# A change to a kernel

A Trainium2 kernel in raw Bass. Each change is traced through the code before it is run; then its result is given, and at the end why.

## The kernel

This version passes the check below. Parts that the changes do not touch are left out, as marked.

~~~python
from contextlib import ExitStack
import concourse.bass as bass
from concourse import mybir
from concourse.alu_op_type import AluOpType as ALU
F32 = mybir.dt.float32
I32 = mybir.dt.int32
ACT = mybir.ActivationFunctionType
AX_X = mybir.AxisListType.X
P = 128
N = 50000
E = 50000
D = 128
MUL = 32
NB = 8
# ... lines 15 to 39 stand in the diff
            return ctx.enter_context(nc.sbuf_tensor(name, shape, dt))
        def psum(name, shape):
            return ctx.enter_context(nc.psum_tensor(name, shape, F32))
        def sem(name):
# ... lines 44 to 66 stand in the diff
        norm = sb("norm", [P, TILES])
        len_all = sb("len_all", [P, TILES])
        len_clip = sb("len_clip", [P, TILES])
        basis_all = sb("basis_all", [P, TILES, NB])
        index_now = sb("index_now", [P, 2, 2, G], I32)
        sender = sb("sender", [P, 2, G, D])
        basis = sb("basis", [P, 2, G * NB])
        dst_now = sb("dst_now", [P, 2, G])
# ... lines 75 to 81 left out
        rowf = sb("rowf", [P, 2, G])
        wts = sb("wts", [P, 2, G, D])
        mid = sb("mid", [P, 2, G, MIDW])
        proj = sb("proj", [P, 2, G, 3 * MUL])
# ... lines 86 to 104 stand in the diff
        ps_wts = psum("ps_wts", [P, G, D])
# ... lines 106 to 117 stand in the diff
        weights = sem("weights")
        zeroed = sem("zeroed")
        index_in = sem("index_in")
        pool_staged = sem("pool_staged")
        pool_passed = sem("pool_passed")
        gathered = [sem(f"gathered{b}") for b in range(2)]
        basis_staged = sem("basis_staged")
# ... lines 125 to 137 left out
        dve_step = sem("dve_step")
        dve_step_dot = sem("dve_step_dot")
        wts_ready = sem("wts_ready")
        mid_ready = sem("mid_ready")
        sum_ps = [sem(f"sum_ps{r}") for r in range(2)]
        sum_ready = [sem(f"sum_ready{r}") for r in range(2)]
# ... lines 144 to 160 stand in the diff
            a = a.unsqueeze(axis)
# ... lines 162 to 226 stand in the diff
                               base=0, pattern=[[-1, P]], channel_multiplier=1).then_inc(consts, 1)
            pool.affine_select(out=earlier[:, :], in_=earlier[:, :], compare_op=ALU.is_gt, fill=0.0,
                               base=0, pattern=[[-1, P]], channel_multiplier=1).then_inc(consts, 1)
            def stage(s, b, gathers=True, scatters=True, reused=True):
                if reused:
                    pool.wait_ge(gathered[b], 8 * G * ((min(s, UNITS) if isinstance(s, int) else s) - b))
                if scatters:
                    pool.wait_ge(rows_ready, s - LAG + 1)
# ... lines 235 to 242 stand in the diff
                if scatters:
                    pool.wait_ge(msg_ready, v + 1)
                pool.sem_inc(pool_passed, 1)
                for i in range(G):
                    if gathers:
                        pool.indirect_dma_start(sender[:, b, i, :], None, x,
# ... lines 249 to 264 stand in the diff
                        stage(s + 1, 1 - b, **following)
            pool.wait_ge(index_in, 1)
            stage(0, 0, scatters=False, reused=False)
# ... lines 268 to 306 stand in the diff
                pe.wait_ge(basis_staged, u + 1)
                if k >= 1:
                    pe.wait_ge(hid1_ready, u)
                pe.transpose(ps_hid[0:G * NB, 2, :], basis[:, b, :], ident[:, :]).then_inc(basisT_ps, 1)
                if k >= 1:
                    pe.wait_ge(same_ready, u)
                for i in range(G):
                    mm = pe.transpose(ps_dst[:, i, :], dst_now[:, b, i:i + 1].broadcast_to([P, P]), ident[:, :])
                mm.then_inc(dst_ps, 1)
# ... lines 316 to 318 left out
                for i in range(G):
                    mm = pe.transpose(ps_sT[:, P * i:P * (i + 1)], sender[:, b, i, :], ident[:, :])
                mm.then_inc(senderT_ps, 1)
            def hidden0(u, k):
                b = k % 2
                pe.wait_ge(basisT_ready, u + 1)
                for q in range(2):
                    mm = pe.matmul(ps_hid[:, q, :], mlp0[:, q, :], basisT[:, b, :], start=True, stop=True)
# ... lines 327 to 368 left out
            def unit(u, k, tail=False):
                if not tail:
                    turn(u, k)
                    hidden0(u, k)
                    project_up(u, k)
                    hidden1(u, k)
                if k >= 1:
                    sums(u - 1, k - 1, 0)
                if not tail:
                    radial(u, k)
                if k >= 1:
                    sums(u - 1, k - 1, 1)
                    project_out(u - 1, k - 1)
            for u in range(2):
                unit(u, u)
            with pe.Fori(1, UNITS // 2) as j:
                for k in range(2):
                    unit(2 * j + k, 4 + k)
            unit(UNITS, UNITS, tail=True)
# ... lines 388 to 402 stand in the diff
                rows = up_raw[MUL + c:MUL + c + 3 * (MUL - 1) + 1:3, MUL * (c + 1):MUL * (c + 2)]
                act.dma_start(rows, W_up1).then_inc(loaded, 16)
            for i in range(G):
                act.dma_start(mlp0[NB * i:NB * (i + 1), i // 2, HID * (i % 2):HID * (i % 2 + 1)], w0
                             ).then_inc(loaded, 16)
            for s in range(2):
                half = slice(HID * s, HID * (s + 1))
                act.dma_start(mlp1[half, half], w1).then_inc(loaded, 16)
                act.dma_start(mlp2[half, s, :], w2).then_inc(loaded, 16)
# ... lines 412 to 422 stand in the diff
            act.activation(basis_all[:, :, :], basis_all[:, :, :], ACT.Square, scale=float(NB - 1)
                           ).then_inc(act_pre, 1)
            act.wait_ge(act_pre, 2)
            act.activation(basis_all[:, :, :], basis_all[:, :, :], ACT.Exp, scale=-0.5).then_inc(act_pre, 1)
# ... lines 427 to 429 left out
            for k in range(4):
                for h in range(2):
                    rows = slice(MUL * k, MUL * (k + 1))
                    y = 3 ** 0.5 if k == 2 or (k == 0 and h == 1) else 1.0
                    mm = act.mul(outw[rows, h, :], out_raw[rows, h, :], by * y)
                mm.then_inc(weights, 1)
# ... lines 436 to 442 stand in the diff
                act.copy(sumT[:, b, 2 * r:2 * r + 2, :, :], ps_sum[r][:, :, :, :]).then_inc(sum_ready[r], 1)
            def msg_out(v, k):
                b = k % 2
                act.wait_ge(msg_ps, v + 1)
                if k >= 2:
                    for i in range(2, G):
                        act.wait_ge(scattered[b][i], 8 * (v - b))
                act.copy(msg[:, b, :, 0:MUL], ps_msg[:, :, 0:MUL])
                act.copy(msg[:, b, :, MUL:D].rearrange("p i (k c) -> p i c k", c=3),
                         ps_msg[:, :, MUL:D].rearrange("p i (c k) -> p i c k", c=3)).then_inc(msg_ready, 1)
            def unit(u, k, tail=False, last=False):
                b = k % 2
                if not tail:
                    act.wait_ge(basisT_ps, u + 1)
                    act.copy(basisT[:, b, :], ps_hid[0:G * NB, 2, :]).then_inc(basisT_ready, 1)
                    act.wait_ge(senderT_ps, u + 1)
                    act.copy(senderT[:, b, :], ps_sT[:, :]).then_inc(senderT_ready, 1)
                    if not last:
                        stage(u + 2, k)
                    act.wait_ge(hid0_ps, u + 1)
                    act.activation(hid0[:, b, :], ps_hid[:, 0:2, :].rearrange("p q e -> p (q e)"), ACT.Silu,
                                   bias=bias0[:, :]).then_inc(hid0_ready, 1)
                if not tail:
                    act.wait_ge(hid1_ps, u + 1)
                    act.activation(hid1[:, b, :], ps_hid[:, 2:4, :].rearrange("p q e -> p (q e)"), ACT.Silu,
                                   bias=bias1[:, :]).then_inc(hid1_ready, 1)
                if k >= 1:
# ... lines 470 to 521 stand in the diff
            dve.reciprocal(norm[:, :], norm[:, :]).then_inc(dve_pre, 1)
            dve.wait_ge(dve_pre, 7)
            dve.tensor_tensor(vec_all[:, :, :], vec_all[:, :, :], wide(norm[:, :], 2, 3), ALU.mult
                              ).then_inc(dve_pre, 1)
            dve.wait_ge(act_pre, 3)
            dve.tensor_tensor(basis_all[:, :, :], basis_all[:, :, :], wide(len_all[:, :], 2, NB), ALU.mult
                              ).then_inc(prepared, 1)
            dve.wait_ge(dve_pre, 8)
# ... lines 530 to 536 stand in the diff
                dve.tensor_tensor(same[:, b, :, :], ps_dst[:, :, :], wide(dst_col, 2, P), ALU.is_equal
                                  ).then_inc(same_ready, 1)
                dve.wait_ge(same_ready, u + 1)
                for i in range(G):
# ... lines 541 to 547 stand in the diff
                dve.wait_ge(dve_step, 5 * u + 3)
                dve.tensor_tensor(index[:, bass.ds(u + LAG, 1), 1, :].rearrange("p s i -> p (s i)"), rowf[:, b, :],
                                  dst_col, ALU.add).then_inc(rows_ready, 1)
            def products(u, k):
# ... lines 552 to 558 left out
                dve.tensor_tensor(w, ps_wts[:, :, :], wide(bias2[:, :], 1, G), ALU.add).then_inc(wts_ready, 1)
# ... lines 560 to 563 left out
                dve.tensor_tensor(md[:, :, 8 * MUL:9 * MUL], w[:, :, MUL:2 * MUL], s, ALU.mult
                                  ).then_inc(dve_step, 1)
                dve.tensor_tensor(pairs[:, :, 1:4, MUL:2 * MUL], v, wide(w[:, :, 2 * MUL:3 * MUL], 2, 3), ALU.mult)
                dve.wait_ge(dve_step, 5 * u + 5)
                dve.tensor_reduce(dot[:, b, :, :], pj.rearrange("p i c k -> p i k c"), AX_X, ALU.add
                                  ).then_inc(dve_step_dot, 1)
                dve.tensor_tensor(pairs[:, :, 1:4, 0:MUL], wide(md[:, :, 8 * MUL:9 * MUL], 2, 3), wide(y, 3, MUL),
                                  ALU.mult)
                dve.wait_ge(dve_step_dot, u + 1)
                dve.tensor_tensor(md[:, :, MUL:2 * MUL], w[:, :, 3 * MUL:D], dot[:, b, :, :], ALU.mult
                                  ).then_inc(mid_ready, 1)
# ... lines 575 to 619 stand in the diff
def kernel(**inputs):
    import numpy as _np
# ... lines 622 to 634 left out
~~~

## The check

Each version is built for the chip and then run in the instruction-level simulator with its race detector on. The run must end, and the outputs must be finite and agree with the reference within bounds. A version can fail by a data race, a semaphore race, a deadlock, NaN or inf, wrong values, a read of memory that it has not written, or a refusal by the build. The simulator fills memory that was never written with NaN and refuses most reads of bytes that still belong to an earlier tile. The race detector takes semaphore waits and drains, with what follows from them, as order. Queue order serves between TensorE's matmuls and transposes, except in the row-tile case below; on another engine it does not order a compute instruction's write after an earlier compute instruction's read, whatever the distance. It also counts as data races, when nothing orders them, two engines on one PSUM bank and 32-partition quadrant, reads included; two matmuls from different row tiles of one tiling mode into one bank and quadrant; and two Pool instructions in which different Q7 cores both read or both write the same 16 partitions, the cores being counted from each operand's start partition. A wait on an engine's compute instruction covers its earlier compute instructions. Most reads of SBUF or PSUM bytes last written under another tensor's name are refused, padding included.

## Change 1, to the kernel above

~~~diff
--- before.py
+++ after.py
@@ -15,25 +15,29 @@
 HID = 64
 AVG = 16.0
 EPS = 1e-5
-PITCH = -(-E // P)
-LAST = E - (P - 1) * PITCH
 G = 4
-UNITS = -(-PITCH // G)
-UNITS += UNITS % 2
+ROWE = G * P
+UNITS = -(-E // ROWE)
+FULL = E // ROWE
 TILES = UNITS * G
+PAIRS = UNITS // 2
 LAG = 4
-LONE = 10
+DELAY = 5
+SPARE = 3 * P
 MIDW = 9 * MUL
 ROWS = 13
 CHUNK = P * ROWS
 CHUNKS = N // CHUNK
 REST = N - CHUNKS * CHUNK
-ZCOLS = 2500
-PIECES = N * D // (P * ZCOLS)
-assert LONE % 2 == 0 and LAG % 2 == 0 and UNITS > LONE + LAG
-assert N * D % (P * ZCOLS) == 0 and PIECES % 2 == 0 and CHUNKS % 2 == 0 and REST <= P
+PIECE = 2500
+PIECES = N // PIECE
+ROUNDS = 3
+SSTEPS = 7 + 3 * ROUNDS
+RSQRT_BITS = float(0x5f3759df)
+assert UNITS % 2 == 0 and LAG % 2 == 0 and UNITS <= P and FULL == UNITS - 1 and FULL >= 96
+assert CHUNKS % 2 == 0 and N % PIECE == 0 and REST <= P
 def bass_gnn(nc, x, src, dst, edge_vec, edge_len, W_up0, W_up1, w0, b0, w1, b1, w2, b2, W_out0, W_out1, out):
-    acc = [nc.dram_tensor(f"acc{m}", (N + P, D), F32, kind="Internal").ap() for m in range(2)]
+    acc = nc.dram_tensor("acc", (N + SPARE, D), F32, kind="Internal").ap()
     ctx = ExitStack()
     with ctx:
         def sb(name, shape, dt=F32):
@@ -44,23 +48,47 @@
             return ctx.enter_context(nc.semaphore(name))
         ident = sb("ident", [P, P])
         earlier = sb("earlier", [P, P])
-        dump_row = sb("dump_row", [P, TILES], I32)
-        dump_rowf = sb("dump_rowf", [P, G])
-        zeros = sb("zeros", [P, ZCOLS])
+        dump_row = sb("dump_row", [P, 2], I32)
+        dump_rowf = sb("dump_rowf", [P, 2])
+        zeros = sb("zeros", [P, SPARE // P, D])
         centers = sb("centers", [P, NB])
         up_raw = sb("up_raw", [P, D])
         up = sb("up", [P, D])
         mlp0 = sb("mlp0", [G * NB, 2, 2 * HID])
         mlp1 = sb("mlp1", [2 * HID, 2 * HID])
         mlp2 = sb("mlp2", [2 * HID, 2, D])
+        start = sb("start", [HID, 2])
         bias0 = sb("bias0", [2 * HID, 1])
         bias1 = sb("bias1", [2 * HID, 1])
         bias2 = sb("bias2", [P, D])
         out_raw = sb("out_raw", [P, 2, 2 * MUL])
         outw = sb("outw", [P, 2, 2 * MUL])
-        src_all = sb("src_all", [P, TILES], I32)
-        dst_int = sb("dst_int", [P, TILES], I32)
-        dst_all = sb("dst_all", [P, TILES])
+        src_raw = sb("src_raw", [UNITS, G, P], I32)
+        dst_raw = sb("dst_raw", [UNITS, G, P], I32)
+        src_rawf = sb("src_rawf", [UNITS, G, P])
+        dst_rawf = sb("dst_rawf", [UNITS, G, P])
+        len_raw = sb("len_raw", [UNITS, G, P])
+        vec_raw = sb("vec_raw", [UNITS, G, P, 3])
+        low_raw = sb("low_raw", [UNITS, G])
+        high_raw = sb("high_raw", [UNITS, G])
+        low = sb("low", [1, UNITS, G])
+        high = sb("high", [1, UNITS, G])
+        meet = sb("meet", [1, TILES])
+        meet_too = sb("meet_too", [1, TILES])
+        piece_int = sb("piece_int", [1, UNITS], I32)
+        pieces = sb("pieces", [1, UNITS])
+        meet_unit = sb("meet_unit", [1, UNITS])
+        by_index = sb("by_index", [1, UNITS])
+        orders = sb("orders", [1, UNITS])
+        scatter_orders = sb("scatter_orders", [1, UNITS], I32)
+        least = [sb(f"least{k}", [1, 2 * P]) for k in range(2)]
+        final_int = sb("final_int", [1, UNITS], I32)
+        rising = sb("rising", [1, UNITS])
+        final = sb("final", [1, 1 + UNITS])
+        fresh = sb("fresh", [1, UNITS])
+        dense_orders = sb("dense_orders", [1, DELAY + UNITS], I32)
+        done_count = sb("done_count", [1, 2], I32)
+        dst_all = sb("dst_all", [P, UNITS, G])
         index = sb("index", [P, UNITS + LAG, 2, G], I32)
         vec_all = sb("vec_all", [P, TILES, 3])
         vec_sq = sb("vec_sq", [P, TILES, 3])
@@ -86,19 +114,16 @@
         dot = sb("dot", [P, 2, G, MUL])
         sumT = sb("sumT", [P, 2, G, 2, P])
         msg = sb("msg", [P, 2, G, D])
-        part0 = sb("part0", [P, 2, ROWS, D])
-        part1 = sb("part1", [P, 2, ROWS, D])
         total = sb("total", [P, 2, ROWS, D])
         normed = sb("normed", [P, 2, ROWS, D])
-        stats = sb("stats", [P, 2, ROWS, 6])
-        mean = sb("mean", [P, 2, ROWS])
-        half_gap = sb("half_gap", [P, 2, ROWS])
-        gap_sq = sb("gap_sq", [P, 2, ROWS])
-        var = sb("var", [P, 2, ROWS])
-        std = sb("std", [P, 2, ROWS])
-        rstd = sb("rstd", [P, 2, ROWS])
-        shift = sb("shift", [P, 2, ROWS])
-        eps = sb("eps", [P, 1])
+        stats = sb("stats", [P, ROWS, 6])
+        mean = sb("mean", [P, ROWS])
+        half_gap = sb("half_gap", [P, ROWS])
+        gap_sq = sb("gap_sq", [P, ROWS])
+        var = sb("var", [P, ROWS])
+        bits = sb("bits", [P, ROWS], I32)
+        rstd = sb("rstd", [P, ROWS])
+        shift = sb("shift", [P, ROWS])
         ps_hid = psum("ps_hid", [P, 4, P])
         ps_sT = psum("ps_sT", [P, G * P])
         ps_up = psum("ps_up", [P, G, D])
@@ -106,12 +131,21 @@
         ps_dst = psum("ps_dst", [P, G, P])
         ps_sum = [psum(f"ps_sum{r}", [P, 2, 2, P]) for r in range(2)]
         ps_msg = psum("ps_msg", [P, G, D])
+        ps_src, ps_len, ps_low, ps_high = ps_sT[:, :].rearrange("p (i e) -> p i e", i=G), ps_wts, ps_msg, ps_hid
+        ps_vec = [ps_up] + [a[:, :, :, :].rearrange("p i h e -> p (i h) e") for a in ps_sum]
         cleared = sem("cleared")
         consts = sem("consts")
         loaded = sem("loaded")
         edges_in = sem("edges_in")
-        acc_init = [[sem(f"acc_init{m}_{k}") for k in range(2)] for m in range(2)]
+        edges_f32 = sem("edges_f32")
+        tile_ends = sem("tile_ends")
+        planes = sem("planes")
+        ends_ps = sem("ends_ps")
+        act_planes = sem("act_planes")
+        acc_init = sem("acc_init")
         spare_rows = sem("spare_rows")
+        table_step = sem("table_step")
+        tables = sem("tables")
         dve_pre = sem("dve_pre")
         act_pre = sem("act_pre")
         prepared = sem("prepared")
@@ -144,17 +178,14 @@
         msg_ps = sem("msg_ps")
         msg_ready = sem("msg_ready")
         scattered = [[sem(f"scattered{b}_{i}") for i in range(G)] for b in range(2)]
-        parts_in = [sem(f"parts_in{b}") for b in range(2)]
-        total_ready = sem("total_ready")
+        total_in = [sem(f"total_in{b}") for b in range(2)]
         stat_step = sem("stat_step")
-        var_ready = sem("var_ready")
-        std_ready = sem("std_ready")
         shift_ready = sem("shift_ready")
         normed_ready = sem("normed_ready")
         stored = [sem(f"stored{b}") for b in range(2)]
         block = ctx.enter_context(nc.Block())
         WEIGHT_DMAS = 1 + 3 + G + 2 + 2 + 4 + 1 + 4
-        SPANS = [(0, 112), (112, 15)]
+        SPANS = [(0, 96), (96, FULL - 96)]
         def column(v):
             return v.rearrange("(k a) -> k a", a=1)
         def wide(a, axis, n):
@@ -162,65 +193,73 @@
             shape = list(a.shape)
             shape[axis] = n
             return a.broadcast_to(shape)
+        def turns(a, w):
+            return a.rearrange("p (j w) (q r) -> p w q j r", w=2, r=2)[:, w]
+        def row_tiles(a, w):
+            return a[:, 2 * w:2 * w + 2, 0:UNITS].rearrange("p q (j r) -> p q j r", r=2)
         @block.sync
         def _(sp):
             sp.wait_ge(zeroed, 1)
-            for m in range(2):
-                sp.dma_start(acc[m][N:N + P, :], zeros[:, 0:D]).then_inc(spare_rows, 16)
-            for m in (1, 0):
-                whole = acc[m][0:N, :].rearrange("n d -> (n d)")
-                for k in range(PIECES):
-                    piece = slice(k * P * ZCOLS, (k + 1) * P * ZCOLS)
-                    source = zeros[:, :] if m == 1 else x.rearrange("n d -> (n d)")[piece].rearrange(
-                        "(p f) -> p f", p=P)
-                    if k >= 2:
-                        sp.wait_ge(acc_init[m][k % 2], 16 * (k // 2))
-                    sp.dma_start(whole[piece].rearrange("(p f) -> p f", p=P), source
-                                 ).then_inc(acc_init[m][k % 2], 16)
-            for i in range(2, G):
+            sp.dma_start(acc[N:N + SPARE, :].rearrange("(p k) d -> p k d", p=P), zeros[:, :, :]).then_inc(spare_rows, 16)
+            for k in range(PIECES):
+                if k >= 1:
+                    sp.wait_ge(acc_init, 16 * k)
+                rows = slice(k * PIECE, (k + 1) * PIECE)
+                to, of = (a[rows, :].rearrange("n d -> (n d)").rearrange("(p f) -> p f", p=P) for a in (acc, x))
+                sp.dma_start(to, of).then_inc(acc_init, 16)
+            sp.wait_ge(acc_init, 16 * PIECES)
+            sp.wait_ge(tables, 1)
+            def load(h, b):
+                c = 2 * h + b
+                sp.wait_ge(normed_ready, c + 1)
+                sp.dma_start(total[:, b, :, :].rearrange("p r d -> p (r d)"),
+                             acc[bass.ds(c * CHUNK, CHUNK), :].rearrange("(p r) d -> p (r d)", p=P)
+                             ).then_inc(total_in[b], 16)
+            def landed(v, b):
+                for i in range(2, G):
+                    sp.wait_ge(scattered[b][i], 8 * (v - b) + 16)
+            with sp.Fori(0, PAIRS) as j:
                 for b in range(2):
-                    sp.wait_ge(scattered[b][i], 8 * UNITS)
-            def load(c, b, first):
-                if not first:
-                    sp.wait_ge(total_ready, c - 1)
-                for part, a in ((part0, acc[0]), (part1, acc[1])):
-                    sp.dma_start(part[:, b, :, :].rearrange("p r d -> p (r d)"),
-                                 a[bass.ds(c * CHUNK, CHUNK), :].rearrange("(p r) d -> p (r d)", p=P)
-                                 ).then_inc(parts_in[b], 16)
-            def store(c, b):
-                sp.wait_ge(normed_ready, c + 1)
-                sp.dma_start(out[bass.ds(c * CHUNK, CHUNK), :].rearrange("(p r) d -> p (r d)", p=P),
-                             normed[:, b, :, :].rearrange("p r d -> p (r d)")).then_inc(stored[b], 16)
-            load(0, 0, True)
-            load(1, 1, True)
-            with sp.Fori(0, CHUNKS // 2 - 1) as i:
+                    v = 2 * j + b
+                    order = sp.value_load(dense_orders[0:1, bass.ds(v + DELAY, 1)], min_val=0,
+                                          max_val=2 * CHUNKS - 2)
+                    for half in range(2):
+                        with sp.If((order // 2 if half else order) % 2):
+                            landed(v, b)
+                            load(order // 4, half)
+            for b in range(2):
+                landed(UNITS - 2 + b, b)
+            done = sp.value_load(done_count[0:1, 0:1], min_val=0, max_val=CHUNKS - 2)
+            with sp.If(done % 2):
+                load(done // 2, 1)
+            with sp.Fori((done + 1) // 2, CHUNKS // 2) as h:
                 for b in range(2):
-                    load(2 * i + 2 + b, b, False)
-                    store(2 * i + b, b)
-            sp.wait_ge(total_ready, CHUNKS - 1)
-            for part, a in ((part0, acc[0]), (part1, acc[1])):
-                sp.dma_start(part[0:REST, 0, 0, :], a[CHUNKS * CHUNK:N, :]).then_inc(parts_in[0], 16)
+                    load(h, b)
+            sp.wait_ge(normed_ready, CHUNKS + 1)
+            sp.dma_start(total[0:REST, 0, 0, :], acc[CHUNKS * CHUNK:N, :]).then_inc(total_in[0], 16)
             for b in range(2):
-                store(CHUNKS - 2 + b, b)
-            sp.wait_ge(normed_ready, CHUNKS + 1)
-            sp.dma_start(out[CHUNKS * CHUNK:N, :], normed[0:REST, 0, 0, :]).then_inc(stored[0], 16)
-            sp.wait_ge(stored[0], 16 * (CHUNKS // 2 + 1))
-            sp.wait_ge(stored[1], 16 * (CHUNKS // 2))
+                sp.wait_ge(stored[b], 16 * (CHUNKS // 2 + 2 - b))
         @block.gpsimd
         def _(pool):
-            pool.memset(src_all[:, :], 0).then_inc(cleared, 1)
-            pool.iota(dump_row[:, :], [[0, TILES]], base=N, channel_multiplier=1).then_inc(cleared, 1)
-            pool.memset(len_all[:, :], 0.0).then_inc(cleared, 1)
-            pool.memset(vec_all[:, :, :], 0.0).then_inc(cleared, 1)
+            pool.memset(src_raw[96:UNITS, :, :], 0).then_inc(cleared, 1)
+            pool.iota(dst_raw[96:UNITS, :, :], [[0, G], [1, P]], base=N + 2 * P, channel_multiplier=0).then_inc(cleared, 1)
+            pool.memset(len_raw[96:UNITS, :, :], 0.0).then_inc(cleared, 1)
+            pool.memset(vec_raw[96:UNITS, :, :, :], 0.0).then_inc(cleared, 1)
             pool.wait_ge(cleared, 4)
-            pool.tensor_copy(dst_int[:, :], dump_row[:, :]).then_inc(cleared, 1)
+            pool.iota(dump_row[:, :], [[P, 2]], base=N, channel_multiplier=1).then_inc(cleared, 1)
             for a in (up_raw[:, :], mlp0[:, :, :], mlp1[:, :], mlp2[:, :, :]):
                 pool.memset(a, 0.0)
             pool.memset(out_raw[:, :, :], 0.0).then_inc(consts, 1)
             for k in range(NB):
                 pool.memset(centers[:, k:k + 1], k / (NB - 1))
             pool.memset(ident[:, :], 0.0)
-            pool.memset(eps[:, :], EPS)
+            pool.iota(by_index[:, :], [[1, UNITS]], base=0, channel_multiplier=0,
+                      allow_small_or_imprecise_dtypes=True)
+            pool.memset(final[:, :], 0.0)
+            pool.memset(dense_orders[:, :], 0)
+            pool.memset(meet[:, :], 0.0)
+            for a in least:
+                pool.memset(a[:, :], float(N))
             pool.memset(earlier[:, :], 1.0).then_inc(consts, 1)
             pool.wait_ge(consts, 2)
             pool.affine_select(out=ident[:, :], in_=ident[:, :], compare_op=ALU.not_equal, fill=1.0,
@@ -235,8 +274,12 @@
                 first, last = (0 if gathers else 1), (2 if scatters else 1)
                 pool.tensor_copy(index_now[:, b, first:last, :], index[:, bass.ds(s, 1), first:last, :]
                                  .rearrange("p s a i -> p (s a) i")).then_inc(pool_staged, 1)
-            def step(s, b, gathers=True, scatters=True, reused=True, lone=False, begins=False, following=None):
+            def step(s, b, gathers=True, scatters=True, reused=True, loop=True, following=None):
                 v, c = s - LAG, (b + LAG) % 2
+                if scatters:
+                    order = pool.value_load(scatter_orders[0:1, bass.ds(v, 1)], min_val=0, max_val=4 * PIECES)
+                    pool.wait_ge(acc_init, 16 * (order // 4) + 16)
+                    meets = [order % 2] + (G - 1) * [(order // 2) % 2]
                 pool.wait_ge(pool_staged, s + 1)
                 if gathers and reused:
                     pool.wait_ge(senderT_ps, s - 1)
@@ -249,16 +292,20 @@
                                                 bass.IndirectOffsetOnAxis(ap=index_now[:, b, 0, i:i + 1], axis=0)
                                                 ).then_inc(gathered[b], 16)
                     if scatters:
-                        back = 1 if lone else 2
-                        if i >= back:
-                            pool.wait_ge(scattered[c][i - back], 8 * (v - c) + 16)
-                            pool.sem_inc(pool_passed, 1)
-                        elif not begins:
-                            pool.wait_ge(scattered[1 - c][G + i - back], 8 * (v - c) + 16 * c)
-                            pool.sem_inc(pool_passed, 1)
-                        m = 1 if lone else i % 2
-                        pool.indirect_dma_start(acc[m], bass.IndirectOffsetOnAxis(ap=index_now[:, b, 1, i:i + 1],
-                                                                                  axis=0),
+                        if i >= 1:
+                            before = scattered[c][i - 1], 8 * (v - c) + 16
+                        else:
+                            before = scattered[1 - c][G - 1], 8 * (v - c) + 16 * c
+                        if i >= 2:
+                            pool.wait_ge(scattered[c][i - 2], 8 * (v - c) + 16)
+                        elif loop:
+                            pool.wait_ge(scattered[1 - c][G - 2 + i], 8 * (v - c) + 16 * c)
+                        if loop:
+                            pool.wait_ge(before[0], before[1] - 16 + 16 * meets[i])
+                        elif i >= 1 or s > LAG:
+                            pool.wait_ge(*before)
+                        pool.sem_inc(pool_passed, 1)
+                        pool.indirect_dma_start(acc, bass.IndirectOffsetOnAxis(ap=index_now[:, b, 1, i:i + 1], axis=0),
                                                 msg[:, c, i, :], None, compute_op=ALU.add
                                                 ).then_inc(scattered[c][i], 16)
                     if i == 1 and following is not None:
@@ -268,39 +315,37 @@
             for s in range(LAG):
                 step(s, s % 2, scatters=False, reused=s >= 2,
                      following=dict(scatters=s + 1 >= LAG, reused=s + 1 >= 2))
-            for k in range(2):
-                pool.wait_ge(acc_init[1][k], 16 * PIECES // 2)
-            pool.wait_ge(spare_rows, 32)
-            step(LAG, 0, lone=True, begins=True, following={})
-            step(LAG + 1, 1, lone=True, following={})
-            with pool.Fori(LAG // 2 + 1, (LONE + LAG) // 2) as j:
-                for b in range(2):
-                    step(2 * j + b, b, lone=True, following={})
-            for k in range(2):
-                pool.wait_ge(acc_init[0][k], 16 * PIECES // 2)
-            with pool.Fori((LONE + LAG) // 2, UNITS // 2 - 1) as j:
+            pool.wait_ge(spare_rows, 16)
+            pool.wait_ge(tables, 1)
+            for s in range(LAG, LAG + 4):
+                step(s, s % 2, loop=False, following={})
+            with pool.Fori((LAG + 4) // 2, PAIRS - 1) as j:
                 for b in range(2):
                     step(2 * j + b, b, following={})
             for s in range(UNITS - 2, UNITS + LAG):
-                step(s, s % 2, gathers=s < UNITS,
+                step(s, s % 2, gathers=s < UNITS, loop=False,
                      following=dict(gathers=s + 1 < UNITS) if s + 1 < UNITS + LAG else None)
-            def add(c, k, rows=ROWS, parts=P):
-                b = k % 2
-                pool.wait_ge(parts_in[b], c * 16 + 32 - 16 * b)
-                if k >= 2:
-                    pool.wait_ge(normed_ready, c - 1)
-                pool.tensor_tensor(total[0:parts, b, 0:rows, :], part0[0:parts, b, 0:rows, :],
-                                   part1[0:parts, b, 0:rows, :], ALU.add).then_inc(total_ready, 1)
-            for c in range(2):
-                add(c, c)
-            with pool.Fori(1, CHUNKS // 2) as j:
-                for k in range(2):
-                    add(2 * j + k, 2 + k)
-            add(CHUNKS, CHUNKS, 1, REST)
         @block.tensor
         def _(pe):
             pe.wait_ge(consts, 4)
+            pe.wait_ge(edges_f32, 1)
+            pe.wait_ge(edges_in, 16 * 12)
+            for a, to in ((src_rawf, ps_src), (dst_rawf, ps_dst), (len_raw, ps_len)):
+                for q in range(G):
+                    mm = pe.transpose(to[:, q, 0:UNITS], a[:, q, :], ident[0:UNITS, 0:UNITS])
+                mm.then_inc(planes, 1)
+            for c, to in enumerate(ps_vec):
+                for q in range(G):
+                    mm = pe.transpose(to[:, q, 0:UNITS], vec_raw[:, q, :, c], ident[0:UNITS, 0:UNITS])
+                mm.then_inc(planes, 1)
+            pe.wait_ge(tile_ends, 2)
+            for a, to in ((low_raw, ps_low), (high_raw, ps_high)):
+                for q in range(G):
+                    mm = pe.transpose(to[0:1, q, 0:UNITS], a[:, q:q + 1], ident[0:UNITS, 0:UNITS])
+                mm.then_inc(ends_ps, 1)
             pe.wait_ge(weights, 5)
+            pe.wait_ge(act_planes, 4)
+            pe.wait_ge(prepared, 5)
             pe.wait_ge(loaded, 16 * WEIGHT_DMAS)
             def turn(u, k):
                 b = k % 2
@@ -388,15 +433,14 @@
         @block.scalar
         def _(act):
             act.wait_ge(cleared, 5)
-            for a, v, w in ((src_all, src, 1), (dst_int, dst, 1), (len_all, edge_len, 1), (vec_all, edge_vec, 3)):
+            for a, v, w in ((src_raw, src, 1), (dst_raw, dst, 1), (len_raw, edge_len, 1), (vec_raw, edge_vec, 3)):
                 flat = v if w == 1 else v.rearrange("e c -> (e c)")
-                to = a if w == 1 else a[:, :, :].rearrange("p t c -> p (t c)")
-                for p0, n in SPANS:
-                    act.dma_start(to[p0:p0 + n, 0:PITCH * w],
-                                 flat[p0 * PITCH * w:(p0 + n) * PITCH * w].rearrange("(p t) -> p t", p=n)
-                                 ).then_inc(edges_in, 16)
-                act.dma_start(to[P - 1:P, 0:LAST * w],
-                             flat[(P - 1) * PITCH * w:E * w].rearrange("(p t) -> p t", p=1)).then_inc(edges_in, 16)
+                to = a[:, :, :].rearrange("r q p -> r (q p)") if w == 1 else a[:, :, :, :].rearrange("r q p c -> r (q p c)")
+                for r0, n in SPANS:
+                    act.dma_start(to[r0:r0 + n, :], flat[r0 * ROWE * w:(r0 + n) * ROWE * w].rearrange("(r e) -> r e", r=n)
+                                  ).then_inc(edges_in, 16)
+                act.dma_start(to[FULL:UNITS, 0:(E - FULL * ROWE) * w],
+                              flat[FULL * ROWE * w:E * w].rearrange("(r e) -> r e", r=1)).then_inc(edges_in, 16)
             act.wait_ge(consts, 1)
             act.dma_start(up_raw[0:MUL, 0:MUL], W_up0).then_inc(loaded, 16)
             for c in range(3):
@@ -412,11 +456,20 @@
                 act.dma_start(bias0[half, :], column(b0)).then_inc(loaded, 16)
                 act.dma_start(bias1[half, :], column(b1)).then_inc(loaded, 16)
             act.dma_start(bias2[:, :], b2.partition_broadcast(P)).then_inc(loaded, 16)
+            for b in range(2):
+                act.dma_start(start[:, b:b + 1], column(b0)).then_inc(stored[b], 16)
             for h in range(2):
                 for k in range(2):
                     w = W_out0 if h == 0 and k == 0 else W_out1
                     act.dma_start(out_raw[2 * MUL * k:2 * MUL * (k + 1), h, MUL * k:MUL * (k + 1)], w
                                  ).then_inc(loaded, 16)
+            len_units = len_all[:, :].rearrange("p (v i) -> p v i", i=G)
+            vec_units = vec_all[:, :, :].rearrange("p (v i) c -> p v i c", i=G)
+            for k, (a, to) in enumerate([(ps_len, len_units)] + [(ps_vec[c], vec_units[:, :, :, c]) for c in range(3)]):
+                act.wait_ge(planes, 3 + k)
+                for w in range(2):
+                    mm = act.copy(turns(to, w), row_tiles(a, w))
+                mm.then_inc(act_planes, 1)
             act.wait_ge(dve_pre, 1)
             act.activation(norm[:, :], norm[:, :], ACT.Sqrt).then_inc(act_pre, 1)
             act.wait_ge(dve_pre, 4)
@@ -436,7 +489,8 @@
             def stage(u, k):
                 b = k % 2
                 act.copy(basis[:, b, :].rearrange("p (i k) -> p i k", k=NB), basis_all[:, bass.ds(u * G, G), :])
-                act.copy(dst_now[:, b, :], dst_all[:, bass.ds(u * G, G)]).then_inc(basis_staged, 1)
+                act.copy(dst_now[:, b, :], dst_all[:, bass.ds(u, 1), :].rearrange("p v i -> p (v i)")
+                         ).then_inc(basis_staged, 1)
             def sums_out(v, k, r):
                 b = k % 2
                 act.wait_ge(sum_ps[r], v + 1)
@@ -470,52 +524,78 @@
                     sums_out(u - 1, k - 1, 0)
                     sums_out(u - 1, k - 1, 1)
                     msg_out(u - 1, k - 1)
-            act.wait_ge(prepared, 3)
+            act.wait_ge(prepared, 5)
+            act.sem_inc(normed_ready, 2)
+            def normalise(h, b, rows=ROWS, parts=P):
+                c = 2 * h + b
+                act.wait_ge(shift_ready, c + 1)
+                act.wait_ge(stored[b], 16 * h + 16)
+                for r in range(rows):
+                    mm = act.activation(normed[0:parts, b, r, :], total[0:parts, b, r, :], ACT.Identity,
+                                        scale=rstd[0:parts, r:r + 1], bias=shift[0:parts, r:r + 1])
+                mm.then_inc(normed_ready, 1)
+                act.wait_ge(normed_ready, c + 3)
+                if parts == P:
+                    to = out[bass.ds(c * CHUNK, CHUNK), :].rearrange("(p r) d -> p (r d)", p=P)
+                    act.dma_start(to, normed[:, b, :, :].rearrange("p r d -> p (r d)")).then_inc(stored[b], 16)
+                else:
+                    act.dma_start(out[CHUNKS * CHUNK:N, :], normed[0:parts, b, 0, :]).then_inc(stored[b], 16)
+            def dense(u):
+                order = act.value_load(dense_orders[0:1, bass.ds(u, 1)], min_val=0, max_val=2 * CHUNKS - 2)
+                for half in range(2):
+                    with act.If((order // 2 if half else order) % 2):
+                        normalise(order // 4, half)
             stage(0, 0)
             stage(1, 1)
             for u in range(2):
                 unit(u, u)
-            with act.Fori(1, UNITS // 2 - 1) as j:
+            act.wait_ge(tables, 1)
+            with act.Fori(1, PAIRS - 1) as j:
                 for k in range(2):
                     unit(2 * j + k, 4 + k)
+                    dense(2 * j + k)
             for u in range(UNITS - 2, UNITS):
                 unit(u, u, last=True)
+                dense(u)
             unit(UNITS, UNITS, tail=True)
-            def normalise(c, k, rows=ROWS, parts=P):
-                b = k % 2
-                act.wait_ge(var_ready, c + 1)
-                act.activation(std[0:parts, b, 0:rows], var[0:parts, b, 0:rows], ACT.Sqrt, bias=eps[0:parts, :]
-                               ).then_inc(std_ready, 1)
-                act.wait_ge(shift_ready, c + 1)
-                if k >= 2:
-                    act.wait_ge(stored[b], c * 8 - 8 * b)
-                for r in range(rows):
-                    mm = act.activation(normed[0:parts, b, r, :], total[0:parts, b, r, :], ACT.Identity,
-                                        scale=rstd[0:parts, b, r:r + 1], bias=shift[0:parts, b, r:r + 1])
-                mm.then_inc(normed_ready, 1)
-            for c in range(2):
-                normalise(c, c)
-            with act.Fori(1, CHUNKS // 2) as j:
-                for k in range(2):
-                    normalise(2 * j + k, 2 + k)
-            normalise(CHUNKS, CHUNKS, 1, REST)
+            done = act.value_load(done_count[0:1, 1:2], min_val=0, max_val=CHUNKS - 2)
+            with act.If(done % 2):
+                normalise(done // 2, 1)
+            with act.Fori((done + 1) // 2, CHUNKS // 2) as h:
+                for b in range(2):
+                    normalise(h, b)
+            normalise(CHUNKS // 2, 0, 1, REST)
         @block.vector
         def _(dve):
-            dve.memset(zeros[:, :], 0.0).then_inc(zeroed, 1)
+            dve.memset(zeros[:, :, :], 0.0).then_inc(zeroed, 1)
             dve.wait_ge(edges_in, 16 * 12)
-            dve.tensor_copy(index[:, 0:UNITS, 0, :], src_all[:, :].rearrange("p (s i) -> p s i", i=G)
-                            ).then_inc(index_in, 1)
-            dve.wait_ge(consts, 4)
+            dve.tensor_copy(src_rawf[:, :, :], src_raw[:, :, :])
+            dve.tensor_copy(dst_rawf[:, :, :], dst_raw[:, :, :]).then_inc(edges_f32, 1)
+            dve.wait_ge(edges_f32, 1)
+            dve.tensor_reduce(low_raw[:, :], dst_rawf[:, :, :], AX_X, ALU.min).then_inc(tile_ends, 1)
+            dve.tensor_reduce(high_raw[:, :], dst_rawf[:, :, :], AX_X, ALU.max).then_inc(tile_ends, 1)
+            dve.wait_ge(planes, 1)
+            for w in range(2):
+                mm = dve.tensor_copy(turns(index[:, 0:UNITS, 0, :], w), row_tiles(ps_src, w))
+            mm.then_inc(index_in, 1)
+            dve.wait_ge(planes, 2)
+            for w in range(2):
+                dve.tensor_copy(turns(dst_all[:, :, :], w), row_tiles(ps_dst, w)).then_inc(prepared, 1)
+            dve.wait_ge(ends_ps, 2)
+            for w in range(2):
+                dve.tensor_copy(turns(low[:, :, :], w), row_tiles(ps_low[0:1, :, :], w))
+                mm = dve.tensor_copy(turns(high[:, :, :], w), row_tiles(ps_high[0:1, :, :], w))
+            mm.then_inc(prepared, 1)
+            dve.wait_ge(act_planes, 4)
             dve.tensor_tensor(vec_sq[:, :, :], vec_all[:, :, :], vec_all[:, :, :], ALU.mult).then_inc(prepared, 1)
-            dve.wait_ge(prepared, 1)
+            dve.wait_ge(prepared, 4)
             dve.tensor_reduce(norm[:, :], vec_sq[:, :, :], AX_X, ALU.add).then_inc(dve_pre, 1)
-            dve.tensor_copy(dump_rowf[:, :], dump_row[:, 0:G]).then_inc(dve_pre, 1)
+            dve.tensor_copy(dump_rowf[:, :], dump_row[:, :]).then_inc(dve_pre, 1)
             dve.tensor_scalar(len_clip[:, :], len_all[:, :], 0.0, 1.0, ALU.max, ALU.min).then_inc(dve_pre, 1)
             dve.wait_ge(dve_pre, 3)
             dve.tensor_tensor(basis_all[:, :, :], wide(len_clip[:, :], 2, NB), wide(centers[:, :], 1, TILES),
                               ALU.subtract).then_inc(dve_pre, 1)
             dve.tensor_scalar(len_all[:, :], len_all[:, :], 1.0, NB ** 0.5, ALU.is_le, ALU.mult).then_inc(dve_pre, 1)
-            dve.tensor_copy(dst_all[:, :], dst_int[:, :]).then_inc(prepared, 1)
             dve.wait_ge(act_pre, 1)
             dve.tensor_scalar(norm[:, :], norm[:, :], 1e-12, None, ALU.add).then_inc(dve_pre, 1)
             dve.wait_ge(dve_pre, 6)
@@ -530,7 +610,7 @@
             dve.wait_ge(loaded, 16 * WEIGHT_DMAS)
             def equal_receivers(u, k):
                 b = k % 2
-                dst_col = dst_all[:, bass.ds(u * G, G)]
+                dst_col = dst_all[:, bass.ds(u, 1), :].rearrange("p v i -> p (v i)")
                 dve.wait_ge(dst_ps, u + 1)
                 if k >= 2:
                     dve.wait_ge(sum_ps[1], u - 1)
@@ -541,7 +621,8 @@
                     mm = dve.tensor_tensor_reduce(junk[:, b, i, :], same[:, b, i, :], earlier[:, :], 1.0, 0.0,
                                                   ALU.mult, ALU.add, count[:, b, i:i + 1])
                 mm.then_inc(dve_step, 1)
-                dve.tensor_tensor(rowf[:, b, :], dump_rowf[:, :], dst_col, ALU.subtract).then_inc(dve_step, 1)
+                dve.tensor_tensor(rowf[:, b, :].rearrange("p (h r) -> p h r", r=2), wide(dump_rowf[:, :], 1, G // 2),
+                                  dst_col.rearrange("p (h r) -> p h r", r=2), ALU.subtract).then_inc(dve_step, 1)
                 dve.wait_ge(dve_step, 5 * u + 2)
                 dve.scalar_tensor_tensor(out=rowf[:, b, :], in0=count[:, b, :], scalar=1.0, in1=rowf[:, b, :],
                                          op0=ALU.min, op1=ALU.mult).then_inc(dve_step, 1)
@@ -575,45 +656,117 @@
             def unit(u, k):
                 equal_receivers(u, k)
                 products(u, k)
-            for u in range(2):
-                unit(u, u)
-            with dve.Fori(1, UNITS // 2) as j:
-                for k in range(2):
-                    unit(2 * j + k, 4 + k)
-            def statistics(c, k, rows=ROWS, parts=P):
-                b = k % 2
-                dve.wait_ge(total_ready, c + 1)
+            def make_orders():
+                steps = [0]
+                def link(ins):
+                    steps[0] += 1
+                    ins.then_inc(table_step, 1)
+                    dve.wait_ge(table_step, steps[0])
+                lo, hi = (a[:, :, :].rearrange("p v i -> p (v i)") for a in (low, high))
+                by_unit = meet[:, :].rearrange("p (v i) -> p v i", i=G)
+                link(dve.tensor_tensor(meet[:, 1:TILES], hi[:, 0:TILES - 1], lo[:, 1:TILES], ALU.is_ge))
+                link(dve.tensor_tensor(meet_too[:, 1:TILES], hi[:, 1:TILES], lo[:, 0:TILES - 1], ALU.is_ge))
+                link(dve.tensor_tensor(meet[:, 1:TILES], meet[:, 1:TILES], meet_too[:, 1:TILES], ALU.mult))
+                link(dve.tensor_reduce(meet_unit[:, :], by_unit[:, :, 1:G], AX_X, ALU.max))
+                link(dve.tensor_reduce(pieces[:, :], high[:, :, :], AX_X, ALU.max))
+                link(dve.tensor_scalar(piece_int[:, :], pieces[:, :], -(PIECE - 1) / 2, 1.0 / PIECE, ALU.add, ALU.mult))
+                link(dve.tensor_copy(pieces[:, :], piece_int[:, :]))
+                link(dve.tensor_scalar(pieces[:, :], pieces[:, :], float(PIECES - 1), 4.0, ALU.min, ALU.mult))
+                link(dve.scalar_tensor_tensor(out=orders[:, :], in0=meet_unit[:, :], scalar=2.0, in1=pieces[:, :],
+                                              op0=ALU.mult, op1=ALU.add))
+                link(dve.tensor_tensor(scatter_orders[:, :], orders[:, :], by_unit[:, :, 0], ALU.add))
+                link(dve.tensor_reduce(least[0][:, 0:UNITS], low[:, :, :], AX_X, ALU.min))
+                link(dve.tensor_copy(least[1][:, 0:UNITS], least[0][:, 1:UNITS + 1]))
+                now, reach = 1, 1
+                link(dve.tensor_scalar(least[0][:, 0:UNITS], least[1][:, 0:UNITS], float(N), None, ALU.min))
+                now = 0
+                while reach < UNITS:
+                    link(dve.tensor_tensor(least[1 - now][:, 0:UNITS], least[now][:, 0:UNITS],
+                                           least[now][:, reach:UNITS + reach], ALU.min))
+                    now, reach = 1 - now, 2 * reach
+                link(dve.tensor_scalar(final_int[:, :], least[now][:, 0:UNITS], -(CHUNK - 1) / 2, 1.0 / CHUNK,
+                                       ALU.add, ALU.mult))
+                link(dve.tensor_copy(rising[:, :], final_int[:, :]))
+                link(dve.tensor_scalar(rising[:, :], rising[:, :], float(CHUNKS - 2), None, ALU.min))
+                link(dve.tensor_tensor(least[0][:, P:P + UNITS], rising[:, :], by_index[:, :], ALU.subtract))
+                now, reach = 0, 1
+                while reach < UNITS:
+                    link(dve.tensor_tensor(least[1 - now][:, P:P + UNITS], least[now][:, P:P + UNITS],
+                                           least[now][:, P - reach:P + UNITS - reach], ALU.min))
+                    now, reach = 1 - now, 2 * reach
+                link(dve.scalar_tensor_tensor(out=final[:, 1:1 + UNITS], in0=least[now][:, P:P + UNITS], scalar=1.0,
+                                              in1=by_index[:, :], op0=ALU.min, op1=ALU.add))
+                link(dve.tensor_tensor(fresh[:, :], final[:, 1:1 + UNITS], final[:, 0:UNITS], ALU.subtract))
+                dve.tensor_copy(done_count[:, 0:1], final[:, UNITS:UNITS + 1])
+                link(dve.tensor_copy(done_count[:, 1:2], final[:, UNITS - DELAY:UNITS - DELAY + 1]))
+                link(dve.tensor_scalar(rising[:, :], final[:, 1:1 + UNITS], -1.0, 0.0, ALU.add, ALU.max))
+                link(dve.tensor_scalar(final_int[:, :], rising[:, :], -0.5, 0.5, ALU.add, ALU.mult))
+                link(dve.tensor_copy(orders[:, :], final_int[:, :]))
+                link(dve.scalar_tensor_tensor(out=rising[:, :], in0=orders[:, :], scalar=-2.0, in1=rising[:, :],
+                                              op0=ALU.mult, op1=ALU.add))
+                link(dve.scalar_tensor_tensor(out=fresh[:, :], in0=rising[:, :], scalar=1.0, in1=fresh[:, :],
+                                              op0=ALU.add, op1=ALU.mult))
+                dve.scalar_tensor_tensor(out=dense_orders[:, DELAY:DELAY + UNITS], in0=orders[:, :],
+                                         scalar=4.0, in1=fresh[:, :], op0=ALU.mult, op1=ALU.add).then_inc(tables, 1)
+                dve.wait_ge(tables, 1)
+            def statistics(h, b, rows=ROWS, parts=P):
+                c = 2 * h + b
+                dve.wait_ge(total_in[b], 16 * h + 16)
                 for r in range(rows):
-                    mm = dve.bn_stats(stats[0:parts, b, r, :], total[0:parts, b, r, :])
+                    mm = dve.bn_stats(stats[0:parts, r, :], total[0:parts, b, r, :])
                 mm.then_inc(stat_step, 1)
-                st = stats[0:parts, b, 0:rows, :]
-                mn, hg, gs = (a[0:parts, b, 0:rows] for a in (mean, half_gap, gap_sq))
-                vr, sd, rs, sh = (a[0:parts, b, 0:rows] for a in (var, std, rstd, shift))
-                dve.wait_ge(stat_step, 5 * c + 1)
+                st = stats[0:parts, 0:rows, :]
+                mn, hg, gs = (a[0:parts, 0:rows] for a in (mean, half_gap, gap_sq))
+                vr, rs, sh = (a[0:parts, 0:rows] for a in (var, rstd, shift))
+                step = SSTEPS * c + 1
+                dve.wait_ge(stat_step, step)
                 dve.tensor_tensor(mn, st[:, :, 1], st[:, :, 4], ALU.add)
                 dve.tensor_tensor(vr, st[:, :, 2], st[:, :, 5], ALU.add)
                 dve.tensor_tensor(hg, st[:, :, 1], st[:, :, 4], ALU.subtract).then_inc(stat_step, 1)
-                dve.wait_ge(stat_step, 5 * c + 2)
-                dve.tensor_scalar(mn, mn, 0.5, None, ALU.mult)
+                dve.wait_ge(stat_step, step + 1)
                 dve.scalar_tensor_tensor(out=gs, in0=hg, scalar=0.25, in1=hg, op0=ALU.mult, op1=ALU.mult
                                          ).then_inc(stat_step, 1)
-                dve.wait_ge(stat_step, 5 * c + 3)
-                dve.scalar_tensor_tensor(out=vr, in0=vr, scalar=1.0 / D, in1=gs, op0=ALU.mult, op1=ALU.add
-                                         ).then_inc(var_ready, 1)
-                dve.wait_ge(std_ready, c + 1)
-                if k >= 2:
-                    dve.wait_ge(normed_ready, c - 1)
-                dve.reciprocal(rs, sd).then_inc(stat_step, 1)
-                dve.wait_ge(stat_step, 5 * c + 4)
-                dve.scalar_tensor_tensor(out=sh, in0=mn, scalar=-1.0, in1=rs, op0=ALU.mult, op1=ALU.mult
+                dve.tensor_scalar(vr, vr, 1.0 / D, EPS, ALU.mult, ALU.add).then_inc(stat_step, 1)
+                dve.wait_ge(stat_step, step + 3)
+                dve.tensor_tensor(vr, vr, gs, ALU.add).then_inc(stat_step, 1)
+                dve.wait_ge(stat_step, step + 4)
+                dve.tensor_scalar(bits[0:parts, 0:rows], vr.bitcast(I32), 1, None, ALU.logical_shift_right
+                                  ).then_inc(stat_step, 1)
+                dve.wait_ge(stat_step, step + 5)
+                dve.wait_ge(normed_ready, c + 2)
+                dve.tensor_scalar(rs.bitcast(I32), bits[0:parts, 0:rows], -1.0, RSQRT_BITS, ALU.mult, ALU.add
+                                  ).then_inc(stat_step, 1)
+                for k in range(ROUNDS):
+                    dve.wait_ge(stat_step, step + 6 + 3 * k)
+                    dve.tensor_tensor(gs, rs, rs, ALU.mult).then_inc(stat_step, 1)
+                    dve.wait_ge(stat_step, step + 7 + 3 * k)
+                    dve.scalar_tensor_tensor(out=gs, in0=gs, scalar=-0.5, in1=vr, op0=ALU.mult, op1=ALU.mult
+                                             ).then_inc(stat_step, 1)
+                    dve.wait_ge(stat_step, step + 8 + 3 * k)
+                    dve.scalar_tensor_tensor(out=rs, in0=gs, scalar=1.5, in1=rs, op0=ALU.add, op1=ALU.mult
+                                             ).then_inc(stat_step, 1)
+                dve.wait_ge(stat_step, step + 6 + 3 * ROUNDS)
+                dve.scalar_tensor_tensor(out=sh, in0=mn, scalar=-0.5, in1=rs, op0=ALU.mult, op1=ALU.mult
                                          ).then_inc(shift_ready, 1)
-                dve.nop().then_inc(stat_step, 1)
-            for c in range(2):
-                statistics(c, c)
-            with dve.Fori(1, CHUNKS // 2) as j:
+            def dense(u):
+                order = dve.value_load(dense_orders[0:1, bass.ds(u, 1)], min_val=0, max_val=2 * CHUNKS - 2)
+                for half in range(2):
+                    with dve.If((order // 2 if half else order) % 2):
+                        statistics(order // 4, half)
+            for u in range(2):
+                unit(u, u)
+            make_orders()
+            with dve.Fori(1, PAIRS) as j:
                 for k in range(2):
-                    statistics(2 * j + k, 2 + k)
-            statistics(CHUNKS, CHUNKS, 1, REST)
+                    unit(2 * j + k, 4 + k)
+                    dense(2 * j + k)
+            done = dve.value_load(done_count[0:1, 1:2], min_val=0, max_val=CHUNKS - 2)
+            with dve.If(done % 2):
+                statistics(done // 2, 1)
+            with dve.Fori((done + 1) // 2, CHUNKS // 2) as h:
+                for b in range(2):
+                    statistics(h, b)
+            statistics(CHUNKS // 2, 0, 1, REST)
 _INS = ['x', 'src', 'dst', 'edge_attr_3', 'edge_weight', 'L0_gnn_W_up0', 'L0_gnn_W_up1', 'L0_gnn_mlp_w0',
         'L0_gnn_mlp_b0', 'L0_gnn_mlp_w1', 'L0_gnn_mlp_b1', 'L0_gnn_mlp_w2', 'L0_gnn_mlp_b2', 'L0_gnn_W_out0',
         'L0_gnn_W_out1']
~~~

### Trace

1. The diff in order.
- Constants: ROWE=512, UNITS=98, FULL=97, TILES=392, PAIRS=49, PIECES=20, CHUNKS=30, REST=80, SSTEPS=16.
- One `acc` of N+384 rows replaces two.
- SBUF: raw edge rows, order tables and `start` are added; `part0` and `part1` go; the statistics become single-buffered.
- PSUM: edge planes alias all eight banks. Semaphores are added and renamed.
- SP: fills `acc` piece by piece, then loads chunks, some during the units.
- Pool: presets rows 96 and 97, initialises tables, and scatters with `meets` and `loop`.
- PE: transposes the edges.
- ACT: loads edges, copies planes, runs `normalise`, stores.
- DVE: planes, `make_orders`, integer-seeded rsqrt, `dense`.

2. Space. The two parts free 26624 bytes per partition and `zeros` frees 8464. Five raw buffers take 10240, `vec_raw` 6144, and the small tables under 18 KiB. Growth is nil.

3. Are the padded edges written? Pool presets partitions 96 and 97, `cleared` reaches 4, Pool waits, and `dump_row` brings 5. ACT waits for 5, then its DMAs cover rows 0..96 and 336 edges of row 97. The wait for 4 also separates Pool operands starting at partition 96 from the full-height one. Every raw byte has a writer.

4. Edge planes. `turns` and `row_tiles` put row 2j+r, chunk 2w+q, into unit 2j+w, tile 2q+r, a complete permutation. `planes` runs 1..6 and ACT waits for 3..6. `prepared` gets 2, 3, 4, 5. PE waits for `act_planes` 4 and `prepared` 5 before reusing the banks. The removed DVE wait on `consts` is replaced through `planes`, since PE waited for `consts` 4. Closed.

5. Tables. The piece rounding has fractions within 0.4998, so it gives the floor. The largest scatter order is 4*19+3=79, within 80. The suffix minimum runs seven doublings; its reads end at column 161 of 256, where N stands. The prefix minimum reads columns 64..97 at reach 64, which hold old suffix minima. Could they lower a result? The entry at 64+v is at least the suffix minimum at v, hence at least `rising` at v. Harmless. `final` rises by at most one per unit. The highest dense order is 54, within 58.

6. Dense handoff. SP uses entry v+5; DVE and ACT use entry u, so the units reach `final` of unit 92, which is `final[UNITS-DELAY]`. A chunk at u needs scatters of u-5, issued in Pool step u-1. That step does not need DVE past unit u-4, so no cycle appears. `normed_ready` starts at 2; load c waits for c+1, meaning chunk c-2 is done. `stored[0]` ends at 17*16 and `stored[1]` at 16*16, matching SP.

7. Statistics counts. The step values run 16c+1 through 16c+16, and the next `bn_stats` adds 16c+17. `rs` is rewritten only after `normed_ready` c+2, so ACT has read the earlier one. `mean` and `stats` reuse follows a wait covering the previous readers. The Newton form (1.5 - 0.5*v*r*r)*r is right.

8. Scatter order at the start. Steps 4..7 use `loop=False`: each scatter waits for its predecessor, a full chain. In the loop, steps 8..95, each scatter always waits for the one two back, while the predecessor wait is reduced by `before[1] - 16 + 16 * meets[i]`. At s=8, i=0: `scattered[1][2]` >= 32, and `scattered[1][3]` >= 16 or 32. Rows of neighbouring non-meeting tiles are disjoint, and their dump rows differ by parity: N+p or N+128+p. Two tiles of one parity depend on the two-back wait.

9. Does that hold where the loop ends? Step 95 has v=91, c=1. Its tile 3 waits for tile 1 of unit 91; with `meets` 0 its wait on `scattered[1][2]` asks only for the previous value 8*90, so tile 2 of unit 91 need not have landed. Step 96 has `loop=False`, v=92, c=0. At i=0, `elif loop` is skipped, and the only scatter wait is `scattered[1][3]` >= 736. A wait for tile 2 of unit 91 itself, `scattered[1][2]` >= 736, is absent.

10. Does another chain cover it? `stage(96)` ran at i=1 of step 95, before that tile 2 was issued. Step 96 waits for `senderT_ps` 95 and `msg_ready` 93. `msg_out(92)` waits for `scattered[0]`, and the latest `scattered[1]` wait behind it is `msg_out(91)`, for unit 89. The one for unit 91 comes in `msg_out(93)`. SP's `landed(91)` releases nothing that Pool waits for here. Whether completion of tile 3 proves tile 2 is left open: the Trainium skill, under "DMA: Bandwidth & Descriptors", says two DMAs through the same engine are not ordered and only the full semaphore count shows landing.

11. Do the two touch the same bytes? Tile (91,2) is row 90 chunk 3 and (92,0) is row 92 chunk 0. Both have r=0, so repeated receivers in each go to N+p. With about one edge per node, repeats at a common p are likely in two tiles of 128. Both DMAs accumulate into that row; the same page warns that an accumulate beside another access of the same bytes must wait for its semaphore. The collision needs `meets` 0 in unit 91, the case the tables exist for (receivers nearly sorted); the draw of `dst` is not printed. With unsorted receivers the bit is 1 and the chain is complete.

12. Weighing. Counts, tables, bank reuse and handoffs close. The one doubt is the loop-to-tail transition, where scatters (91,2) and (92,0) may both update dump rows with no wait for tile 2's own semaphore between them. Dump rows are never output, so values would survive. A data race is the forecast, with doubt left for the receivers' order and how the detector treats DMAs of one queue.

Verdict before the run: it fails with a data race (chance of passing: 42 in 100).

### Result

The version passed the check.

## Why change 1 passed

A near version failed with a semaphore race:

~~~text
SemaphoreRace: SP (I-246) increments semaphore 155:total_in from 496 to 512 and is not ordered after DVE (I-3406)'s wait for it >= 496, which can be met by SP (I-242) (incremented it to 496) and also by this update: on hardware the wait may pass after either.
~~~

From that version to this one (the hunks that bear on the fault; 7 others are left out):

~~~diff
--- before.py
+++ after.py
@@ -179,9 +179,9 @@
         msg_ready = sem("msg_ready")
         scattered = [[sem(f"scattered{b}_{i}") for i in range(G)] for b in range(2)]
-        total_in = sem("total_in")
+        total_in = [sem(f"total_in{b}") for b in range(2)]
         stat_step = sem("stat_step")
         shift_ready = sem("shift_ready")
         normed_ready = sem("normed_ready")
-        stored = sem("stored")
+        stored = [sem(f"stored{b}") for b in range(2)]
         block = ctx.enter_context(nc.Block())
         WEIGHT_DMAS = 1 + 3 + G + 2 + 2 + 4 + 1 + 4
@@ -210,11 +210,10 @@
             sp.wait_ge(acc_init, 16 * PIECES)
             sp.wait_ge(tables, 1)
-            def load(c):
-                n = c + 1
-                sp.wait_ge(total_in, 16 * n)
-                sp.wait_ge(normed_ready, n)
-                sp.dma_start(total[:, bass.ds(n % 2, 1), :, :].rearrange("p b r d -> p (b r d)"),
+            def load(h, b):
+                c = 2 * h + b
+                sp.wait_ge(normed_ready, c + 1)
+                sp.dma_start(total[:, b, :, :].rearrange("p r d -> p (r d)"),
                              acc[bass.ds(c * CHUNK, CHUNK), :].rearrange("(p r) d -> p (r d)", p=P)
-                             ).then_inc(total_in, 16)
+                             ).then_inc(total_in[b], 16)
             def landed(v, b):
                 for i in range(2, G):
@@ -224,16 +223,21 @@
                     v = 2 * j + b
                     order = sp.value_load(dense_orders[0:1, bass.ds(v + DELAY, 1)], min_val=0,
-                                          max_val=2 * CHUNKS - 1)
-                    with sp.If(order % 2):
-                        landed(v, b)
-                        load(order // 2)
+                                          max_val=2 * CHUNKS - 2)
+                    for half in range(2):
+                        with sp.If((order // 2 if half else order) % 2):
+                            landed(v, b)
+                            load(order // 4, half)
             for b in range(2):
                 landed(UNITS - 2 + b, b)
-            done = sp.value_load(done_count[0:1, 0:1], min_val=0, max_val=CHUNKS - 1)
-            with sp.Fori(done, CHUNKS) as c:
-                load(c)
+            done = sp.value_load(done_count[0:1, 0:1], min_val=0, max_val=CHUNKS - 2)
+            with sp.If(done % 2):
+                load(done // 2, 1)
+            with sp.Fori((done + 1) // 2, CHUNKS // 2) as h:
+                for b in range(2):
+                    load(h, b)
             sp.wait_ge(normed_ready, CHUNKS + 1)
-            sp.dma_start(total[0:REST, (CHUNKS + 1) % 2, 0, :], acc[CHUNKS * CHUNK:N, :]).then_inc(total_in, 16)
-            sp.wait_ge(stored, 16 * (CHUNKS + 2))
+            sp.dma_start(total[0:REST, 0, 0, :], acc[CHUNKS * CHUNK:N, :]).then_inc(total_in[0], 16)
+            for b in range(2):
+                sp.wait_ge(stored[b], 16 * (CHUNKS // 2 + 2 - b))
         @block.gpsimd
         def _(pool):
@@ -523,24 +527,23 @@
             act.wait_ge(prepared, 5)
             act.sem_inc(normed_ready, 2)
-            def normalise(c, rows=ROWS, parts=P):
-                n = c + 1
-                act.wait_ge(shift_ready, n)
-                half = bass.ds(n % 2, 1)
+            def normalise(h, b, rows=ROWS, parts=P):
+                c = 2 * h + b
+                act.wait_ge(shift_ready, c + 1)
+                act.wait_ge(stored[b], 16 * h + 16)
                 for r in range(rows):
-                    mm = act.activation(normed[0:parts, half, r, :].rearrange("p b d -> p (b d)"),
-                                        total[0:parts, half, r, :].rearrange("p b d -> p (b d)"), ACT.Identity,
+                    mm = act.activation(normed[0:parts, b, r, :], total[0:parts, b, r, :], ACT.Identity,
                                         scale=rstd[0:parts, r:r + 1], bias=shift[0:parts, r:r + 1])
                 mm.then_inc(normed_ready, 1)
-                act.wait_ge(normed_ready, n + 2)
-                act.wait_ge(stored, 16 * n)
+                act.wait_ge(normed_ready, c + 3)
                 if parts == P:
                     to = out[bass.ds(c * CHUNK, CHUNK), :].rearrange("(p r) d -> p (r d)", p=P)
-                    act.dma_start(to, normed[:, half, :, :].rearrange("p b r d -> p (b r d)")).then_inc(stored, 16)
+                    act.dma_start(to, normed[:, b, :, :].rearrange("p r d -> p (r d)")).then_inc(stored[b], 16)
                 else:
-                    act.dma_start(out[CHUNKS * CHUNK:N, :], normed[0:parts, n % 2, 0, :]).then_inc(stored, 16)
+                    act.dma_start(out[CHUNKS * CHUNK:N, :], normed[0:parts, b, 0, :]).then_inc(stored[b], 16)
             def dense(u):
-                order = act.value_load(dense_orders[0:1, bass.ds(u, 1)], min_val=0, max_val=2 * CHUNKS - 1)
-                with act.If(order % 2):
-                    normalise(order // 2)
+                order = act.value_load(dense_orders[0:1, bass.ds(u, 1)], min_val=0, max_val=2 * CHUNKS - 2)
+                for half in range(2):
+                    with act.If((order // 2 if half else order) % 2):
+                        normalise(order // 4, half)
             stage(0, 0)
             stage(1, 1)
@@ -695,18 +701,23 @@
                 link(dve.tensor_copy(done_count[:, 1:2], final[:, UNITS - DELAY:UNITS - DELAY + 1]))
                 link(dve.tensor_scalar(rising[:, :], final[:, 1:1 + UNITS], -1.0, 0.0, ALU.add, ALU.max))
-                dve.scalar_tensor_tensor(out=dense_orders[:, DELAY:DELAY + UNITS], in0=rising[:, :],
-                                         scalar=2.0, in1=fresh[:, :], op0=ALU.mult, op1=ALU.add).then_inc(tables, 1)
+                link(dve.tensor_scalar(final_int[:, :], rising[:, :], -0.5, 0.5, ALU.add, ALU.mult))
+                link(dve.tensor_copy(orders[:, :], final_int[:, :]))
+                link(dve.scalar_tensor_tensor(out=rising[:, :], in0=orders[:, :], scalar=-2.0, in1=rising[:, :],
+                                              op0=ALU.mult, op1=ALU.add))
+                link(dve.scalar_tensor_tensor(out=fresh[:, :], in0=rising[:, :], scalar=1.0, in1=fresh[:, :],
+                                              op0=ALU.add, op1=ALU.mult))
+                dve.scalar_tensor_tensor(out=dense_orders[:, DELAY:DELAY + UNITS], in0=orders[:, :],
+                                         scalar=4.0, in1=fresh[:, :], op0=ALU.mult, op1=ALU.add).then_inc(tables, 1)
                 dve.wait_ge(tables, 1)
-            def statistics(c, rows=ROWS, parts=P):
-                n = c + 1
-                dve.wait_ge(total_in, 16 * n + 16)
-                half = bass.ds(n % 2, 1)
+            def statistics(h, b, rows=ROWS, parts=P):
+                c = 2 * h + b
+                dve.wait_ge(total_in[b], 16 * h + 16)
                 for r in range(rows):
-                    mm = dve.bn_stats(stats[0:parts, r, :], total[0:parts, half, r, :].rearrange("p b d -> p (b d)"))
+                    mm = dve.bn_stats(stats[0:parts, r, :], total[0:parts, b, r, :])
                 mm.then_inc(stat_step, 1)
                 st = stats[0:parts, 0:rows, :]
                 mn, hg, gs = (a[0:parts, 0:rows] for a in (mean, half_gap, gap_sq))
                 vr, rs, sh = (a[0:parts, 0:rows] for a in (var, rstd, shift))
-                step = SSTEPS * (n - 1) + 1
+                step = SSTEPS * c + 1
                 dve.wait_ge(stat_step, step)
                 dve.tensor_tensor(mn, st[:, :, 1], st[:, :, 4], ALU.add)
~~~

The easy place to break is the handoff of a loaded chunk from SP to DVE. Load c signals `total_in[b]`, and DVE waits `dve.wait_ge(total_in[b], 16 * h + 16)`. The next increment of that semaphore is load c+2, which first waits `sp.wait_ge(normed_ready, c + 1)`, taken at c+2: c+3. Only `normalise(c)` brings that value, after `shift_ready` c+1, which DVE signals after its own wait. So every increment is ordered after the previous wait.

The near version had one `total_in`. A first increment of 16, which load 0 waits for and whose line is not printed, and 30 loads reach 496, the value DVE awaits for chunk 29 (16*31). The last load, I-246, waits `sp.wait_ge(normed_ready, CHUNKS + 1)`: 31, supplied by `normalise(28)`. Nothing puts it after DVE's wait for chunk 29 or after load 29's increment, which that wait counts, and it raises 496 to 512. The rule comes from the message.

With the split, the last load raises `total_in[0]` from 240 to 256. The wait that 240 satisfied belongs to chunk 28, and `normed_ready` 31 proves it done. Chunk 29 uses `total_in[1]`. The DMA skill page likewise advises one semaphore per in-flight slot.

The pass does not establish what protects the tail scatters; the printed code does not determine the `meets` bits for these inputs.

The trace in hindsight. Steps 9 to 12 turned a conditional doubt into the forecast. For unit 92, tile 0, the `elif loop` wait is skipped, and the `elif i >= 1 or s > LAG` branch waits only for tile 3 of unit 91. With `meets` 0 no printed wait ahead of that scatter is on tile 2 of unit 91's own semaphore at 736. But the forecast race would need `meets` 0. Step 11 noted that `dst` is not printed, then step 12 still ranked the race first. With `meets` 1, step 95 waits for tile 2 before tile 3 and the chain is complete. The pass does not show whether this was the case or whether the detector accepted the queued DMAs.

With `meets` 0 the passing version still has no wait for tile 2's own semaphore there. With `meets` 0 this was not run on a chip. Step 12's "values would survive" was not shown: `make_orders` compares only neighbouring tiles, so nothing printed rules out that tile 2 of unit 91 and tile 0 of unit 92 share a real receiver row, besides the dump rows that no output reads.

Step 6 gave "load c waits for c+1, meaning chunk c-2 is done", but used it only for counts. It never asked whether that wait also orders each `total_in[b]` increment after DVE's preceding wait. That semaphore risk was the one to close.

To carry over. When DMAs for alternating buffers signal waits by count, check that each increment is ordered after the previous wait on the same semaphore or after the increments that wait counted, including the remainder load after the loop. A possible race that depends on unprinted inputs should stay conditional.
